# A change to a kernel

A Trainium2 kernel in raw Bass. Each change is traced through the code before it is run; then its result is given, and at the end why.

## The inputs

From the reference program:

~~~python
kernel_name = 'mk_decoder_preln_d1_seqx_r4_190f8e'
~~~

The reference program's inputs, by name, type and shape:

~~~text
x: float32 [64, 128, 256]
ctx_1024: float32 [64, 128, 256]
L0_attn_wq: float32 [256, 256]
L0_attn_bq: float32 [256]
L0_attn_wk: float32 [256, 256]
L0_attn_bk: float32 [256]
L0_attn_wv: float32 [256, 256]
L0_attn_bv: float32 [256]
L0_attn_wo: float32 [256, 256]
L0_attn_bo: float32 [256]
L0_ffn_gate_w: float32 [256, 8]
L0_ffn_w1: float32 [8, 256, 512]
L0_ffn_b1: float32 [8, 512]
L0_ffn_ln1_g: float32 [8, 512]
L0_ffn_ln1_b: float32 [8, 512]
L0_ffn_w2: float32 [8, 512, 256]
L0_ffn_b2: float32 [8, 256]
L0_ffn_ln_g: float32 [256]
L0_ffn_ln_b: float32 [256]
~~~

## The kernel

This version passes the check below. Parts that the changes do not touch are left out, as marked.

~~~python
from contextlib import ExitStack
import concourse.bass as bass
from concourse import mybir
F32 = mybir.dt.float32
BF16 = mybir.dt.bfloat16
I32 = mybir.dt.int32
U32 = mybir.dt.uint32
ALU = mybir.AluOpType
ACT = mybir.ActivationFunctionType
AX = mybir.AxisListType
P = 128
D = 256
KC = D // P
HEADS = 16
DK = D // HEADS
HC = HEADS // KC
ROW = D + 2
TOP = 10
MIN_TOP = 3
HU = HC * TOP
G = 8
# ... lines 22 to 24 left out
EPS = 1e-5
# ... lines 26 to 28 left out
PATH_UNROLL = 14
FREE = 16
ROWS = 16
def decoder_layer(nc, x, ctx_rows, ctx_cols, w_qkv, b_qv, b_k, w_o, b_o, gate_w, w1, b1, ln1_g, ln1_b,
                  w2, b2, ln_g, ln_b, out):
    B = x.shape[0]
    NG = B // G
# ... lines 36 to 47 left out
    with es:
# ... lines 49 to 51 left out
        def sem(name, start=0):
            phase.append(nc.alloc_semaphore(name=name))
            if start:
                nc.gpsimd.sem_inc(phase[-1], start)
            return phase[-1]
# ... lines 57 to 63 left out
        ident = sb("ident", [P, P])
        iota_f1 = sb("iota_f1", [P, P])
# ... lines 66 to 72 left out
        seq_rows = sb("seq_rows", [P, G, P], BF16)
        first_head = sb("first_head", [P, P], BF16)
        head_of_row = sb("head_of_row", [P, HEADS])
        neg_half = sb("neg_half", [P, P])
        before = sb("before", [P, P], BF16)
# ... lines 78 to 83 left out
        tile_expert = sb("tile_expert", [P, NS], I32)
        tile_addr = sb("tile_addr", [P, NS], I32)
        from_8 = sb("from_8", [P, G, EXPERTS])
# ... lines 87 to 92 stand in the diff
        def carver():
            at = [0]
            def carve(*shape, dt=F32, rows=P):
                n = 1
                for s in shape:
                    n *= s
                words = n if dt != BF16 else (n + 1) // 2
                v = arena[0:rows, at[0]:at[0] + words]
                at[0] += words
                assert at[0] <= ARENA, at[0]
                if dt != F32:
                    v = v.bitcast(dt)
                if len(shape) > 1:
                    names = "abcd"[:len(shape)]
                    v = v.rearrange(f"p ({' '.join(names)}) -> p {' '.join(names)}",
                                    **dict(zip(names, shape)))
                return v
# ... lines 110 to 112 left out
        with nc.Block() as block:
# ... lines 114 to 158 left out
            def _(dve):
                dve.wait_ge(made, 9)
                dve.tensor_reduce(head_of_row[:, :], ident[:, :].rearrange("p (s h) -> p h s", h=HEADS),
                                  AX.X, ALU.max).then_inc(sem("head_of_row_made"), 1)
        next_phase()
        carve = carver()
# ... lines 165 to 170 stand in the diff
        k_t = carve(G, KC, P)
        c1 = carve(G, D)
        c2 = carve(G, D)
        c3 = carve(G, D)
        sel = carve(G, KC * HU)
        q_sel = carve(G, KC * HU)
        a_t = carve(G, KC * HU)
# ... lines 178 to 184 stand in the diff
        b_k_sb = carve(KC)
        b_o_sb = carve(D)
        sum_q = carve(P)
        max_q = carve(P)
        mean_q = carve(P)
# ... lines 190 to 195 stand in the diff
        score = carve(P)
        score_t = carve(P)
        score_u = carve(P)
# ... lines 199 to 212 left out
        idx_cols = carve(KC, G, rows=HU)
        neg_max = carve(G, KC, rows=HU)
        e_sum = carve(G, KC, rows=HU)
        e_rec = carve(G, KC, rows=HU)
        BANKS = 4
        e_buf = carve(G, KC, P)
        o_sel = carve(G, KC, P)
# ... lines 220 to 231 stand in the diff
        stats_a, moments_a, rstd_a, xn_ready = sem("stats_a"), sem("moments_a"), sem("rstd_a"), sem("xn_ready")
        x_res_ready = sem("x_res_ready")
        xnt_psum, xnt_ready = sem("xnt_psum"), sem("xnt_ready")
        q_psum, q_ready = sem("q_psum"), sem("q_ready")
        v_psum, v_ready = sem("v_psum"), sem("v_ready")
        x_res_loaded = sem("x_res_loaded")
        kt_psum, kt_ready = sem("kt_psum"), sem("kt_ready")
        sum_q_done, max_q_done, mean_q_done = sem("sum_q_done"), sem("max_q_done"), sem("mean_q_done")
        centred, shifted, expd, squared = sem("centred"), sem("shifted"), sem("expd"), sem("squared")
        sum_sq_done, rec_e_done, sum_e_done = sem("sum_sq_done"), sem("rec_e_done"), sem("sum_e_done")
        prob_done, logp_done, plogp_done = sem("prob_done"), sem("logp_done"), sem("plogp_done")
        score_step = sem("score_step")
        l2_in_done, l2_done = sem("l2_in_done"), sem("l2_done")
        score_ready, score_psum = sem("score_ready"), sem("score_psum")
        top_step = sem("top_step")
        sample_var = sem("sample_var")
        eps_a, eps_b = sem("eps_a"), sem("eps_b")
        variance_ready, deviation_ready = sem("variance_ready"), sem("deviation_ready")
        factor_ready, keep_psum = sem("factor_ready"), sem("keep_psum")
        idx_rows_ready, idx_cols_psum, idx_cols_ready = (
            sem("idx_rows_ready"), sem("idx_cols_psum"), sem("idx_cols_ready"))
        sel_t_ready = sem("sel_t_ready")
        idx_psum, sel_ready = sem("idx_psum"), sem("sel_ready")
# ... lines 255 to 257 left out
        o_psum, e_rec_done, o_ready = sem("o_psum"), sem("e_rec_done"), sem("o_ready")
        mt_psum, mt_ready = sem("mt_psum"), sem("mt_ready")
        attn_psum, x1_ready = sem("attn_psum"), sem("x1_ready")
# ... lines 261 to 270 stand in the diff
                dve.bn_stats(stats[:, b, :], src(b)).then_inc(s_stats, 1)
            for b in range(G):
# ... lines 273 to 288 stand in the diff
                              dram[bass.ds(g * G + half * G // 2, G // 2)].rearrange(pattern, **(
                                  {"p": P} if "(" in pattern else {}))).then_inc(done, 16)
        def heads(t):
# ... lines 292 to 297 stand in the diff
                sp.dma_start(w_qkv_sb, w_qkv.rearrange("(c p) n -> p c n", p=P)).then_inc(weights_in, 16)
                sp.dma_start(w_o_sb, w_o.rearrange("(c p) n -> p c n", p=P)).then_inc(weights_in, 16)
                sp.dma_start(b_qv_sb, b_qv.partition_broadcast(P)).then_inc(weights_in, 16)
                sp.dma_start(b_o_sb, b_o.partition_broadcast(P)).then_inc(weights_in, 16)
# ... lines 302 to 360 stand in the diff
                            .then_inc(sample_var, 1)
# ... lines 362 to 382 stand in the diff
                    for b in range(G):
                        operands_and_bank(pe, g, b, ready, read)
                        for c in range(KC):
# ... lines 386 to 401 stand in the diff
                                ins = pe.matmul(bank(1, b)[:, c * HU:(c + 1) * HU], q_buf[:, b, c * P:(c + 1) * P],
                                                sel[:, b, c * HU:(c + 1) * HU], start=True, stop=True)
                            ins.then_inc(qs_psum, 1)
                    if f is not None:
                        project_rows(f, 0, xnt_ready, q_ready, q_psum)
                    if k is not None:
# ... lines 408 to 423 left out
                    if k is not None:
                        for b in range(G):
                            operands_and_bank(pe, k, b, e_ready, at_ready)
                            for c in range(KC):
                                ins = pe.transpose(bank(1, b)[:, c * HU:(c + 1) * HU], e_buf[0:HU, b, c, :],
                                                   ident[0:HU, 0:HU])
                            ins.then_inc(at_psum, 1)
                        for b in range(G):
                            operands_and_bank(pe, k, b, at_ready, o_ready)
                            for c in range(KC):
                                ins = pe.matmul(bank(1, b)[0:HU, c * P:(c + 1) * P],
# ... lines 435 to 443 stand in the diff
                            for c in range(KC):
                                ins = pe.matmul(bank(1, b)[:, c * P:(c + 1) * P], o_sel[0:HU, b, c, :],
                                                sel_t[:, b, c, :], start=True, stop=True)
                            ins.then_inc(mt_psum, 1)
                        for b in range(G):
                            operands_and_bank(pe, k, b, mt_ready, x1_ready)
                            for c in range(KC):
# ... lines 451 to 474 stand in the diff
                        pe.wait_ge(idx_rows_ready, f + 1)
                        for c in range(KC):
# ... lines 477 to 495 stand in the diff
                            for c in range(KC):
                                ins = act.activation(e_buf[0:HU, b, c, :], bank(1, b)[0:HU, c * P:(c + 1) * P],
                                                     ACT.Exp, bias=neg_max[:, b, c:c + 1],
                                                     accum_out=e_sum[:, b, c:c + 1])
                            ins.then_inc(e_ready, 1)
                    if f is not None:
                        for b in range(G):
                            act.wait_ge(kt_psum, f * G + (b + 1))
                            for c in range(KC):
                                ins = act.activation(k_t[:, b, c, :], bank(0, b)[:, c * P:(c + 1) * P],
                                                     ACT.Identity, bias=b_k_sb[:, c:c + 1])
                            ins.then_inc(kt_ready, 1)
                    if k is not None:
                        for b in range(G):
                            act.wait_ge(at_psum, k * G + (b + 1))
                            act.activation(a_t[:, b, :], bank(1, b)[:, 0:KC * HU], ACT.Copy).then_inc(at_ready, 1)
                    if f is not None:
                        act.wait_ge(centred, f + 1)
                        act.activation(c1, c1, ACT.Square).then_inc(squared, 1)
                        act.wait_ge(shifted, f + 1)
                        act.activation(c2, c2, ACT.Exp).then_inc(expd, 1)
                    if k is not None:
                        for b in range(G):
                            act.wait_ge(mt_psum, k * G + (b + 1))
                            act.activation(m_t[:, b, :, :].rearrange("p c n -> p (c n)"), bank(1, b), ACT.Copy)\
                               .then_inc(mt_ready, 1)
                    if f is not None:
# ... lines 523 to 528 stand in the diff
                            act.activation(e_buf[:, b, :, :].rearrange("p c n -> p (c n)"), bank(1, b),
                                           ACT.Square).then_inc(ynt_ready, 1)
                    if f is not None:
# ... lines 532 to 554 stand in the diff
                    def step(ins):
                        nonlocal n
# ... lines 557 to 559 left out
                    dve.wait_ge(score_psum, f + 1)
# ... lines 561 to 588 left out
                    dve.tensor_tensor(idx_rows, idx1.unsqueeze(1).to_broadcast([P, HEADS, TOP]),
                                      head_of_row[:, :].unsqueeze(2).to_broadcast([P, HEADS, TOP]), ALU.mult)\
                       .then_inc(idx_rows_ready, 1)
# ... lines 592 to 609 stand in the diff
                            dve.tensor_scalar(sel[:, b, :], bank(1, b)[:, 0:KC * HU], iota_p1[:, 0:1], None,
                                              ALU.is_equal).then_inc(sel_ready, 1)
                        for b in range(G):
                            dve.wait_ge(qs_psum, k * G + (b + 1))
# ... lines 614 to 621 stand in the diff
                            dve.tensor_reduce(neg_max[:, b, :],
                                              bank(1, b)[0:HU, :].rearrange("p (c n) -> p c n", c=KC),
                                              AX.X, ALU.max, negate=True).then_inc(max_ready, 1)
                    if f is not None:
                        dve.wait_ge(q_ready, f * G + G)
                        q = heads(q_buf)
                        dve.tensor_reduce(head_grid(sum_q), q, AX.X, ALU.add).then_inc(sum_q_done, 1)
# ... lines 629 to 634 stand in the diff
                        dve.wait_ge(e_rec_done, k + 1)
                        for b in range(G):
                            dve.wait_ge(o_psum, k * G + (b + 1))
                            for c in range(KC):
                                ins = dve.scalar_tensor_tensor(
                                    o_sel[0:HU, b, c, :], bank(1, b)[0:HU, c * P:(c + 1) * P],
                                    e_rec[:, b, c:c + 1], head_block2[:, :, :].rearrange("p h d -> p (h d)"),
# ... lines 642 to 690 stand in the diff
        upper = carve(P, P, rows=B)
        code = carve(P, P, dt=BF16, rows=B)
        junk = carve(P, 2, rows=B)
# ... lines 694 to 703 left out
        with nc.Block() as block:
# ... lines 705 to 710 left out
            def _(pool):
# ... lines 712 to 716 left out
                with pool.Fori(0, TURNS) as t:
                    pool.wait_ge(row_done, t * ROWS + ROWS + FREE)
                    apart(pool)
                    rows = bass.ds(t * ROWS, ROWS)
# ... lines 721 to 728 left out
            def _(act):
                with act.Fori(0, TURNS) as t:
# ... lines 731 to 733 left out
                    act.activation(flat, flat, ACT.Sign, scale=-1.0).then_inc(sem_sign, 1)
                    act.wait_ge(sem_sign, t + 1)
                    apart(act)
                    act.activation(flat, flat, ACT.Relu).then_inc(is_up_done, 1)
            @block.vector
            def _(dve):
# ... lines 740 to 755 left out
                for h in range(4):
                    rows = slice(h * P // 4, (h + 1) * P // 4)
# ... lines 758 to 763 left out
                    dve.scalar_tensor_tensor(code_flat[:, at], upper_flat[:, at], 1.0, code_flat[:, at],
                                             ALU.is_lt, ALU.mult).then_inc(gated_done, 1)
                    dve.wait_ge(gated_done, h + 1)
                    dve.tensor_tensor_scan(upper_flat[:, at], upper_flat[:, at], code_flat[:, at],
                                           0.0, ALU.mult, ALU.add).then_inc(scan_done, 1)
                dve.wait_ge(scan_done, 4)
                def follow(i, before_it):
# ... lines 771 to 773 left out
                    dve.scalar_tensor_tensor(
                        junk, iota_256[0:B, :].rearrange("p (j t) -> p j t", t=2), codes[:, at_col(i + 1)],
                        upper[:, at_row(i), :].unsqueeze(2).to_broadcast([B, P, 2]),
                        ALU.is_equal, ALU.mult, accum_out=codes[:, at_col(i)]).then_inc(path_step, 1)
# ... lines 778 to 783 left out
                done = (P - 1) % PATH_UNROLL
# ... lines 785 to 789 left out
        carve = carver()
# ... lines 791 to 799 left out
        rows = [carve(G, ROW) for _ in range(2)]
# ... lines 801 to 847 left out
        with nc.Block() as block:
            @block.sync
            def _(sp):
# ... lines 851 to 853 left out
                with sp.Fori(0, NG) as g:
                    seqs = bass.ds(g * G, G)
# ... lines 856 to 861 left out
                    sp.dma_start(x2_dram[seqs].rearrange("g p d -> p g d"), x2).then_inc(x2_stored, 16)
                sp.wait_ge(x2_stored, 16 * NG + FREE)
                sp.wait_ge(null_out, 16)
            @block.gpsimd
            def _(pool):
# ... lines 867 to 875 left out
                for t, src in ((b1_sb, b1), (g1_sb, ln1_g), (be1_sb, ln1_b), (b2_sb, b2)):
                    pool.dma_start(t, src.partition_broadcast(P)).then_inc(moe_weights_in, 16)
# ... lines 878 to 883 left out
                def group(g, first=False):
                    inverse_deviation(pool, g, moments_c, eps_c, rstd_c)
                    for k in range(2):
# ... lines 887 to 890 left out
                        pool.tensor_copy(rows[k][:, :, D + 1], pair_row[:, k, :]).then_inc(pair_rows_put, 1)
# ... lines 892 to 898 left out
                    for b in range(G):
                        for k in range(2):
                            pool.wait_ge(xf_copied, g * G + (b + 1))
                            apart(pool)
                            pool.indirect_dma_start(
                                out=slots[:, :],
                                out_offset=bass.IndirectOffsetOnAxis(ap=spot_i[:, k, b:b + 1], axis=0),
                                in_=rows[k][:, b, :], in_offset=None).then_inc(scattered[k][b], 16)
# ... lines 907 to 915 left out
                for k in range(2):
                    for b in range(G):
                        pool.wait_ge(scattered[k][b], 16 * NG)
                pool.wait_ge(moe_weights_in, 16 * (4 + 2 * EXPERTS))
            @block.tensor
            def _(pe):
                pe.transpose(ps[0][:, 0:B], codes[:, 1:P + 1], ident[0:B, 0:B]).then_inc(codes_psum, 1)
                pe.transpose(ps[1][:, 0:B], codes[:, 0:P], ident[0:B, 0:B]).then_inc(codes_psum, 1)
# ... lines 924 to 956 left out
            def _(act):
                def group(g, first=False):
# ... lines 959 to 962 left out
                    for b in range(G):
# ... lines 964 to 966 left out
                        act.activation(rows[1][:, b, 0:D], rows[0][:, b, 0:D], ACT.Copy).then_inc(xf_copied, 1)
# ... lines 968 to 973 left out
            def _(dve):
# ... lines 975 to 982 left out
                def group(g, first=False):
# ... lines 984 to 997 left out
                    layer_norm(dve, g, lambda b: x2[:, b, :], lambda b: rows[0][:, b, 0:D],
                               stats_c, moments_c, rstd_c, xf_ready,
                               before_tile=lambda b: dve.wait_ge(x2_ready, g * G + (b + 1 + FREE)))
# ... lines 1001 to 1011 left out
                    src = logits
                    for k in range(2):
# ... lines 1014 to 1018 left out
                        if k == 0:
                            step(dve.scalar_tensor_tensor(masked, hot[0], -3e38, logits, ALU.mult, ALU.add))
                            src = masked
# ... lines 1022 to 1072 left out
        carve = carver()
# ... lines 1074 to 1275 left out
        carve = carver()
# ... lines 1277 to 1295 left out
        with nc.Block() as block:
# ... lines 1297 to 1323 left out
            def _(act):
                with act.Fori(0, NG // SETS) as n:
                    for j in range(SETS):
# ... lines 1327 to 1330 left out
                        for b in range(G):
                            at = n * (SETS * G) + (j * G + b)
                            act.activation(xfc[:, b, :], res[j][:, b, :], ACT.Identity,
                                           bias=xf_scale[:, 1, bass.ds(at, 1)],
# ... lines 1335 to 1407 left out
~~~

## The check

Each version is built for the chip and then run in the instruction-level simulator with its race detector on. The run must end, and the outputs must be finite and agree with the reference within bounds. A version can fail by a data race, a semaphore race, a deadlock, NaN or inf, wrong values, a read of memory that it has not written, or a refusal by the build. The simulator fills memory that was never written with NaN and refuses most reads of bytes that still belong to an earlier tile.

## Change 1, to the kernel above

~~~diff
--- before.py
+++ after.py
@@ -87,6 +87,7 @@
         stats = sb("stats", [P, G, 6])
         moments = sb("moments", [P, G, 2])
         rstd = sb("rstd", [P, G])
+        norm = (stats, moments, rstd)
         exponents = sb("exponents", [P, G + 1])
         ARENA = 45200
         arena = sb("arena", [P, ARENA])
@@ -165,6 +166,7 @@
         x_in = carve(G, D)
         x_res = carve(G, D)
         xn = carve(G, D)
+        yn = carve(G, D)
         xn_t = carve(G, KC, P)
         q_buf = carve(G, D)
         v_buf = carve(G, D)
@@ -178,7 +180,7 @@
         sel_t = carve(G, KC, P, rows=HU)
         dist = carve(G, P)
         ctx_t = carve(G, KC, P)
-        ctx_sq = carve(G, KC, P)
+        ctx_row = carve(G, D)
         w_qkv_sb = carve(KC, 3 * D)
         w_o_sb = carve(KC, D)
         b_qv_sb = carve(2 * D)
@@ -190,6 +192,8 @@
         sum_sq = carve(P)
         sum_e = carve(P)
         rec_e = carve(P)
+        norm_next = (carve(G, 6), carve(G, 2), carve(G))
+        ctx_norm = carve(G)
         sum_pl = carve(P)
         mean_sq = carve(P)
         l2 = carve(P)
@@ -220,12 +224,12 @@
         m_t = carve(G, KC, P)
         def bank(side, b):
             return ps[side * BANKS + b % BANKS][:, 0:D]
-        def operands_and_bank(pe, g, b, ready, done):
+        def operands_and_bank(pe, g, b, ready, done, done_start=0):
             if b < BANKS:
                 pe.wait_ge(ready, g * G + (b + BANKS + 1))
             else:
                 pe.wait_ge(ready, g * G + (b + 1))
-                pe.wait_ge(done, g * G + (b - BANKS + 1))
+                pe.wait_ge(done, g * G + (b - BANKS + 1 + done_start))
         weights_in = sem("attn_weights_in")
         x_loaded, ctx_loaded = sem("x_loaded"), sem("ctx_loaded")
         x1_stored, dist_stored = sem("x1_stored", FREE), sem("dist_stored", FREE)
@@ -261,10 +265,11 @@
         stats_b, moments_b, rstd_b, yn_ready = (
             sem("stats_b"), sem("moments_b"), sem("rstd_b"), sem("yn_ready", FREE))
         ynt_psum, ynt_ready = sem("ynt_psum"), sem("ynt_ready")
-        ctx_sq_ready = sem("ctx_sq_ready")
+        norm_ready, ctx_row_loaded = sem("norm_ready", FREE), sem("ctx_row_loaded")
         sem_idx1 = sem("idx1_done")
-        dist_psum, dist_sq_ready, dist_ready = sem("dist_psum"), sem("dist_sq_ready"), sem("dist_ready", FREE)
-        def layer_norm(dve, g, src, dst, s_stats, s_mom, s_rstd, s_out, before_tile=None):
+        dist_psum, dist_sq_ready, dist_ready = sem("dist_psum"), sem("dist_sq_ready", FREE), sem("dist_ready", FREE)
+        def moments_of(dve, g, src, s_stats, s_mom, before_tile=None, norm=norm):
+            stats, moments, _ = norm
             for b in range(G):
                 if before_tile:
                     before_tile(b)
@@ -273,16 +278,22 @@
                 dve.wait_ge(s_stats, g * G + (b + 1))
                 apart(dve)
                 dve.bn_aggr(moments[:, b, :], stats[:, b, :]).then_inc(s_mom, 1)
+        def normalise(dve, g, src, dst, s_rstd, s_out, norm=norm):
+            _, moments, rstd = norm
             dve.wait_ge(s_rstd, g + 1)
             for b in range(G):
                 dve.tensor_scalar(dst(b), src(b), moments[:, b, 0:1], rstd[:, b:b + 1],
                                   ALU.subtract, ALU.mult).then_inc(s_out, 1)
-        def inverse_deviation(pool, g, s_mom, s_eps, s_rstd):
+        def layer_norm(dve, g, src, dst, s_stats, s_mom, s_rstd, s_out, before_tile):
+            moments_of(dve, g, src, s_stats, s_mom, before_tile)
+            normalise(dve, g, src, dst, s_rstd, s_out)
+        def inverse_deviation(pool, g, s_mom, s_eps, s_rstd, norm=norm):
+            _, moments, rstd = norm
             pool.wait_ge(s_mom, g * G + G)
             apart(pool)
-            pool.tensor_scalar(rstd[:, :], moments[:, :, 1], EPS, None, ALU.add).then_inc(s_eps, 1)
+            pool.tensor_scalar(rstd[:, 0:G], moments[:, :, 1], EPS, None, ALU.add).then_inc(s_eps, 1)
             pool.wait_ge(s_eps, g + 1)
-            pool.tensor_tensor(rstd[:, :], rstd[:, :], exponents[:, 0:G], ALU.pow).then_inc(s_rstd, 1)
+            pool.tensor_tensor(rstd[:, 0:G], rstd[:, 0:G], exponents[:, 0:G], ALU.pow).then_inc(s_rstd, 1)
         def load_group(eng, tile, dram, g, done, pattern="g p d -> p g d"):
             for half in range(2):
                 eng.dma_start(tile[:, half * G // 2:(half + 1) * G // 2],
@@ -292,6 +303,10 @@
             return t.rearrange("p g (h d) -> p g h d", h=HEADS)
         def per_head(t):
             return t.rearrange("p (g h) -> p g h", g=G).unsqueeze(3).to_broadcast([P, G, HEADS, DK])
+        def evacuate(eng, g, buf, bias, psum, done, seqs):
+            for b in seqs:
+                eng.wait_ge(psum, g * G + (b + 1))
+                eng.tensor_tensor(buf[:, b, :], bank(0, b), bias, ALU.add).then_inc(done, 1)
         with nc.Block() as block:
             @block.sync
             def _(sp):
@@ -302,59 +317,62 @@
                 with nc.allow_non_contiguous_dma(reason="256 biases, one per partition"):
                     sp.dma_start(b_k_sb, b_k.rearrange("(c p) -> p c", p=P)).then_inc(weights_in, 16)
                 load_group(sp, x_in, x, 0, x_loaded)
-                def turn(f, following, k):
+                def turn(k, n, following):
                     if k is not None:
                         sp.wait_ge(x1_stored, k * 16 + FREE)
                         apart(sp)
                         sp.wait_ge(yn_ready, k * G + FREE)
                         load_group(sp, x_res, x, k, x_res_loaded)
-                        sp.wait_ge(dist_ready, k * G + FREE)
+                        sp.wait_ge(norm_ready, k * G + FREE)
+                        load_group(sp, ctx_row, ctx_rows, k, ctx_row_loaded)
+                        sp.wait_ge(dist_ready, k + FREE)
                         load_group(sp, ctx_t, ctx_cols, k, ctx_loaded, "g (c p) n -> p g c n")
-                    if f is not None:
-                        sp.wait_ge(xn_ready, f * G + G)
+                    if n is not None:
+                        sp.wait_ge(xn_ready, n * G + G)
                         apart(sp)
                         load_group(sp, x_in, x, following, x_loaded)
                     if k is not None:
                         seqs = bass.ds(k * G, G)
                         sp.wait_ge(x1_ready, k * G + G)
                         sp.dma_start(x1_dram[seqs].rearrange("g p d -> p g d"), x_res).then_inc(x1_stored, 16)
-                        sp.wait_ge(dist_ready, k * G + (G + FREE))
+                        sp.wait_ge(dist_ready, k + (1 + FREE))
                         sp.dma_start(dist_dram[seqs].rearrange("g p d -> p g d"), dist)\
                           .then_inc(dist_stored, 16)
-                turn(0, 1 % NG, None)
-                with sp.Fori(0, NG - 1) as g:
-                    following = sp.snap((g + 2) % NG)
-                    turn(g + 1, following, g)
-                turn(None, None, NG - 1)
+                turn(None, 0, 1)
+                turn(None, 1, 2)
+                with sp.Fori(0, NG - 2) as g:
+                    following = sp.snap((g + 3) % NG)
+                    turn(g, g + 2, following)
+                turn(NG - 2, None, None)
+                turn(NG - 1, None, None)
                 sp.wait_ge(x_loaded, 32 * (NG + 1))
                 sp.wait_ge(x1_stored, 16 * NG + FREE)
                 sp.wait_ge(dist_stored, 16 * NG + FREE)
             @block.gpsimd
             def _(pool):
                 pool.wait_ge(weights_in, 16 * 5)
-                def turn(f, k):
-                    if f is not None:
-                        inverse_deviation(pool, f, moments_a, eps_a, rstd_a)
-                    if k is not None:
-                        pool.wait_ge(x_res_loaded, k * 32 + 32)
-                        pool.tensor_tensor(x_res, x_res, b_o_sb.unsqueeze(1).to_broadcast([P, G, D]), ALU.add)\
-                            .then_inc(x_res_ready, 1)
-                        pool.wait_ge(ctx_loaded, k * 32 + 32)
-                        pool.tensor_tensor(ctx_sq, ctx_t, ctx_t, ALU.mult).then_inc(ctx_sq_ready, 1)
+                def turn(f, k, n):
                     if f is not None:
                         q = heads(q_buf)
                         pool.wait_ge(mean_q_done, f + 1)
                         pool.tensor_tensor(heads(c1), q, per_head(mean_q), ALU.subtract).then_inc(centred, 1)
                         pool.wait_ge(max_q_done, f + 1)
                         pool.tensor_tensor(heads(c2), q, per_head(max_q), ALU.subtract).then_inc(shifted, 1)
+                    if n is not None:
+                        inverse_deviation(pool, n, moments_a, eps_a, rstd_a, norm_next)
+                    if k is not None:
+                        pool.wait_ge(x_res_loaded, k * 32 + 32)
+                        pool.tensor_tensor(x_res, x_res, b_o_sb.unsqueeze(1).to_broadcast([P, G, D]), ALU.add)\
+                            .then_inc(x_res_ready, 1)
+                    if f is not None:
                         pool.wait_ge(rec_e_done, f + 1)
                         pool.tensor_tensor(heads(c2), heads(c2), per_head(rec_e), ALU.mult).then_inc(prob_done, 1)
+                    if k is not None:
+                        inverse_deviation(pool, k, moments_b, eps_b, rstd_b)
+                    if f is not None:
                         pool.wait_ge(prob_done, f + 1)
                         pool.wait_ge(logp_done, f + 1)
                         pool.tensor_tensor(c3, c3, c2, ALU.mult).then_inc(plogp_done, 1)
-                    if k is not None:
-                        inverse_deviation(pool, k, moments_b, eps_b, rstd_b)
-                    if f is not None:
                         pool.wait_ge(variance_ready, f + 1)
                         apart(pool)
                         pool.tensor_scalar(t_dev, t_mom[:, 1:2], P / (P - 1), None, ALU.mult)\
@@ -362,21 +380,23 @@
                         pool.wait_ge(sample_var, f + 1)
                         pool.tensor_tensor(t_dev, t_dev, exponents[:, G:G + 1], ALU.pow)\
                             .then_inc(deviation_ready, 1)
-                turn(0, None)
-                with pool.Fori(0, NG - 1) as g:
-                    turn(g + 1, g)
-                turn(None, NG - 1)
+                turn(None, None, 0)
+                turn(0, None, 1)
+                with pool.Fori(0, NG - 2) as g:
+                    turn(g + 1, g, g + 2)
+                turn(NG - 1, NG - 2, None)
+                turn(None, NG - 1, None)
             @block.tensor
             def _(pe):
                 pe.wait_ge(weights_in, 16 * 5)
                 flat_idx = idx_rows.rearrange("p h u -> p (h u)")
-                def transposes(side, g, ready, head, read, done):
+                def transposes(side, g, rows, ready, head, read, done):
                     for b in range(G):
                         pe.wait_ge(ready, g * G + (b + 1 + head))
                         if b >= BANKS:
                             pe.wait_ge(read, g * G + (b - BANKS + 1))
                         for c in range(KC):
-                            ins = pe.transpose(bank(side, b)[:, c * P:(c + 1) * P], xn[:, b, c * P:(c + 1) * P],
+                            ins = pe.transpose(bank(side, b)[:, c * P:(c + 1) * P], rows[:, b, c * P:(c + 1) * P],
                                                ident[:, :])
                         ins.then_inc(done, 1)
                 def project_rows(g, column, ready, read, done):
@@ -386,16 +406,24 @@
                             ins = pe.matmul(bank(0, b), xn_t[:, b, c, :], w_qkv_sb[:, c, column:column + D],
                                             start=(c == 0), stop=(c == KC - 1))
                         ins.then_inc(done, 1)
-                def turn(f, k):
-                    if f is not None:
-                        transposes(0, f, xn_ready, 0, xnt_ready, xnt_psum)
-                    if k is not None:
-                        pe.wait_ge(idx_rows_ready, k + 1)
-                        for b in range(G):
-                            if b >= BANKS:
-                                pe.wait_ge(sel_ready, k * G + (b - BANKS + 1))
-                            pe.matmul(bank(1, b)[:, 0:KC * HU], seq_rows[:, b, :], flat_idx,
-                                      start=True, stop=True).then_inc(idx_psum, 1)
+                def distances(k, seqs):
+                    for b in seqs:
+                        operands_and_bank(pe, k, b, ynt_ready, dist_sq_ready, FREE)
+                        for c in range(KC):
+                            pe.matmul(bank(1, b)[:, 0:P], ctx_t[:, b, c, :], xn_t[:, b, c, :],
+                                      start=(c == 0), stop=False)
+                        for c in range(KC):
+                            ins = pe.matmul(bank(1, b)[:, 0:P], neg_half[:, :], e_buf[:, b, c, :],
+                                            start=False, stop=(c == KC - 1))
+                        ins.then_inc(dist_psum, 1)
+                def kept_queries(b):
+                    pe.matmul(bank(1, b)[:, 0:KC * HU], seq_rows[:, b, :], flat_idx,
+                              start=True, stop=True).then_inc(idx_psum, 1)
+                def turn(f, k, n):
+                    if k is not None:
+                        for b in range(BANKS, G):
+                            pe.wait_ge(sel_ready, k * G + (b - BANKS + 1))
+                            kept_queries(b)
                         for b in range(G):
                             operands_and_bank(pe, k, b, sel_ready, qs_ready)
                             for c in range(KC):
@@ -435,9 +463,6 @@
                                                 a_t[:, b, c * HU:(c + 1) * HU],
                                                 v_buf[:, b, c * P:(c + 1) * P], start=True, stop=True)
                             ins.then_inc(o_psum, 1)
-                    if f is not None:
-                        project_rows(f, D, kt_ready, v_ready, v_psum)
-                    if k is not None:
                         pe.wait_ge(sel_t_ready, k + 1)
                         for b in range(G):
                             operands_and_bank(pe, k, b, o_ready, mt_ready)
@@ -451,24 +476,19 @@
                                 ins = pe.matmul(bank(1, b), m_t[:, b, c, :], w_o_sb[:, c, :],
                                                 start=(c == 0), stop=(c == KC - 1))
                             ins.then_inc(attn_psum, 1)
-                        transposes(1, k, yn_ready, FREE, ynt_ready, ynt_psum)
-                        pe.wait_ge(ctx_sq_ready, k + 1)
-                        for b in range(G):
-                            operands_and_bank(pe, k, b, ynt_ready, dist_sq_ready)
-                            for c in range(KC):
-                                pe.matmul(bank(1, b)[:, P:P + 1], ctx_sq[:, b, c, :], neg_half[:, 0:1],
-                                          start=(c == 0), stop=(c == KC - 1))
-                            for c in range(KC):
-                                pe.matmul(bank(1, b)[:, 0:P], ctx_t[:, b, c, :], xn_t[:, b, c, :],
-                                          start=(c == 0), stop=False)
-                            for c in range(KC):
-                                ins = pe.matmul(bank(1, b)[:, 0:P], neg_half[:, :], e_buf[:, b, c, :],
-                                                start=False, stop=(c == KC - 1))
-                            ins.then_inc(dist_psum, 1)
+                    if f is not None:
+                        project_rows(f, D, kt_ready, v_ready, v_psum)
+                    if k is not None:
+                        transposes(1, k, yn, yn_ready, FREE, ynt_ready, ynt_psum)
+                        pe.wait_ge(ctx_loaded, k * 32 + 32)
+                        distances(k, range(BANKS))
                     if f is not None:
                         pe.wait_ge(v_ready, f * G + G)
                         pe.wait_ge(score_ready, f + 1)
                         pe.transpose(bank(0, 0)[:, 0:P], score, ident[:, :]).then_inc(score_psum, 1)
+                    if k is not None:
+                        distances(k, range(BANKS, G))
+                    if f is not None:
                         pe.wait_ge(factor_ready, f + 1)
                         pe.matmul(bank(0, 1)[:, 0:1], first_head[:, :], factor, start=True, stop=True)\
                           .then_inc(keep_psum, 1)
@@ -477,19 +497,23 @@
                             ins = pe.matmul(bank(0, 2)[0:HU, c * G:(c + 1) * G], flat_idx[:, c * HU:(c + 1) * HU],
                                             seq_rows[:, :, 0], start=True, stop=True)
                         ins.then_inc(idx_cols_psum, 1)
-                turn(0, None)
-                with pe.Fori(0, NG - 1) as g:
-                    turn(g + 1, g)
-                turn(None, NG - 1)
+                        if k is not None:
+                            pe.wait_ge(dist_sq_ready, k * G + (G + FREE))
+                        for b in range(BANKS):
+                            kept_queries(b)
+                        pe.wait_ge(idx_cols_ready, f + 1)
+                    if n is not None:
+                        transposes(0, n, xn, xn_ready, 0, xnt_ready, xnt_psum)
+                turn(None, None, 0)
+                turn(0, None, 1)
+                with pe.Fori(0, NG - 2) as g:
+                    turn(g + 1, g, g + 2)
+                turn(NG - 1, NG - 2, None)
+                turn(None, NG - 1, None)
             @block.scalar
             def _(act):
                 act.wait_ge(weights_in, 16 * 5)
-                def turn(f, k):
-                    if f is not None:
-                        for b in range(G):
-                            act.wait_ge(xnt_psum, f * G + (b + 1))
-                            act.activation(xn_t[:, b, :, :].rearrange("p c n -> p (c n)"), bank(0, b), ACT.Copy)\
-                               .then_inc(xnt_ready, 1)
+                def turn(f, k, n):
                     if k is not None:
                         for b in range(G):
                             act.wait_ge(max_ready, k * G + (b + 1))
@@ -523,6 +547,10 @@
                         act.wait_ge(prob_done, f + 1)
                         act.activation(c3, c2, ACT.Ln, bias=tiny[:, 0:1]).then_inc(logp_done, 1)
                     if k is not None:
+                        act.wait_ge(ctx_row_loaded, k * 32 + 32)
+                        for b in range(G):
+                            act.activation(ctx_row[:, b, :], ctx_row[:, b, :], ACT.Square,
+                                           accum_out=ctx_norm[:, b:b + 1]).then_inc(norm_ready, 1)
                         for b in range(G):
                             act.wait_ge(ynt_psum, k * G + (b + 1))
                             act.activation(xn_t[:, b, :, :].rearrange("p c n -> p (c n)"), bank(1, b), ACT.Copy)
@@ -532,23 +560,30 @@
                         act.wait_ge(l2_in_done, f + 1)
                         act.activation(l2, mean_sq, ACT.Sqrt).then_inc(l2_done, 1)
                     if k is not None:
+                        act.wait_ge(norm_ready, k * G + (G + FREE))
                         act.wait_ge(dist_stored, k * 16 + FREE)
                         for b in range(G):
-                            act.wait_ge(dist_sq_ready, k * G + (b + 1))
-                            act.activation(dist[:, b, :], dist[:, b, :], ACT.Sqrt, scale=-2.0)\
-                               .then_inc(dist_ready, 1)
-                turn(0, None)
-                with act.Fori(0, NG - 1) as g:
-                    turn(g + 1, g)
-                turn(None, NG - 1)
+                            act.wait_ge(dist_psum, k * G + (b + 1))
+                            act.activation(dist[:, b, :], bank(1, b)[:, 0:P], ACT.Relu,
+                                           bias=ctx_norm[:, b:b + 1], scale=-2.0).then_inc(dist_sq_ready, 1)
+                    if n is not None:
+                        for b in range(G):
+                            act.wait_ge(xnt_psum, n * G + (b + 1))
+                            act.activation(xn_t[:, b, :, :].rearrange("p c n -> p (c n)"), bank(0, b), ACT.Copy)\
+                               .then_inc(xnt_ready, 1)
+                    if k is not None:
+                        act.wait_ge(dist_sq_ready, k * G + (G + FREE))
+                        act.activation(dist, dist, ACT.Sqrt).then_inc(dist_ready, 1)
+                turn(None, None, 0)
+                turn(0, None, 1)
+                with act.Fori(0, NG - 2) as g:
+                    turn(g + 1, g, g + 2)
+                turn(NG - 1, NG - 2, None)
+                turn(None, NG - 1, None)
             @block.vector
             def _(dve):
                 dve.wait_ge(weights_in, 16 * 5)
                 head_grid = lambda t: t.rearrange("p (g h) -> p g h", g=G)
-                def evacuate(g, buf, bias, psum, done):
-                    for b in range(G):
-                        dve.wait_ge(psum, g * G + (b + 1))
-                        dve.tensor_tensor(buf[:, b, :], bank(0, b), bias, ALU.add).then_inc(done, 1)
                 def top_queries(f):
                     TS = 13
                     n = 0
@@ -592,18 +627,7 @@
                     dve.wait_ge(idx_cols_psum, f + 1)
                     dve.tensor_copy(idx_cols, bank(0, 2)[0:HU, 0:KC * G].rearrange("p (c g) -> p c g", c=KC))\
                        .then_inc(idx_cols_ready, 1)
-                    dve.wait_ge(idx_cols_ready, f + 1)
-                    for c in range(KC):
-                        ins = dve.tensor_tensor(sel_t[:, :, c, :],
-                                                iota_f1[0:HU, :].unsqueeze(1).to_broadcast([HU, G, P]),
-                                                idx_cols[:, c, :].unsqueeze(2).to_broadcast([HU, G, P]),
-                                                ALU.is_equal)
-                    ins.then_inc(sel_t_ready, 1)
-                def turn(f, k):
-                    if f is not None:
-                        dve.wait_ge(x_loaded, f * 32 + 32)
-                        layer_norm(dve, f, lambda b: x_in[:, b, :], lambda b: xn[:, b, :],
-                                   stats_a, moments_a, rstd_a, xn_ready)
+                def turn(f, k, n):
                     if k is not None:
                         for b in range(G):
                             dve.wait_ge(idx_psum, k * G + (b + 1))
@@ -614,8 +638,15 @@
                             dve.tensor_tensor(q_sel[:, b, :], bank(1, b)[:, 0:KC * HU],
                                               head_block[:, :, :, :].rearrange("p c h u -> p (c h u)"),
                                               ALU.mult).then_inc(qs_ready, 1)
-                    if f is not None:
-                        evacuate(f, q_buf, b_qv_sb[:, 0:D], q_psum, q_ready)
+                        dve.wait_ge(idx_cols_ready, k + 1)
+                        for c in range(KC):
+                            ins = dve.tensor_tensor(sel_t[:, :, c, :],
+                                                    iota_f1[0:HU, :].unsqueeze(1).to_broadcast([HU, G, P]),
+                                                    idx_cols[:, c, :].unsqueeze(2).to_broadcast([HU, G, P]),
+                                                    ALU.is_equal)
+                        ins.then_inc(sel_t_ready, 1)
+                    if f is not None:
+                        evacuate(dve, f, q_buf, b_qv_sb[:, 0:D], q_psum, q_ready, range(G))
                     if k is not None:
                         for b in range(G):
                             dve.wait_ge(s_psum, k * G + (b + 1))
@@ -629,6 +660,9 @@
                         dve.wait_ge(sum_q_done, f + 1)
                         dve.tensor_scalar(mean_q, sum_q, 1.0 / DK, None, ALU.mult).then_inc(mean_q_done, 1)
                         dve.tensor_reduce(head_grid(max_q), q, AX.X, ALU.max).then_inc(max_q_done, 1)
+                    if n is not None:
+                        dve.wait_ge(x_loaded, n * 32 + 32)
+                        moments_of(dve, n, lambda b: x_in[:, b, :], stats_a, moments_a, norm=norm_next)
                     if k is not None:
                         dve.wait_ge(e_ready, k * G + G)
                         dve.reciprocal(e_rec, e_sum).then_inc(e_rec_done, 1)
@@ -642,49 +676,50 @@
                                     ALU.mult, ALU.mult)
                             ins.then_inc(o_ready, 1)
                     if f is not None:
-                        evacuate(f, v_buf, b_qv_sb[:, D:2 * D], v_psum, v_ready)
-                        dve.wait_ge(squared, f + 1)
-                        dve.tensor_reduce(head_grid(sum_sq), heads(c1), AX.X, ALU.add).then_inc(sum_sq_done, 1)
                         dve.wait_ge(expd, f + 1)
                         dve.tensor_reduce(head_grid(sum_e), heads(c2), AX.X, ALU.add).then_inc(sum_e_done, 1)
                         dve.wait_ge(sum_e_done, f + 1)
                         dve.reciprocal(rec_e, sum_e).then_inc(rec_e_done, 1)
+                    if k is not None:
+                        dve.wait_ge(x_res_ready, k + 1)
+                        for b in range(G):
+                            dve.wait_ge(attn_psum, k * G + (b + 1))
+                            dve.tensor_tensor(x_res[:, b, :], x_res[:, b, :], bank(1, b), ALU.add)\
+                               .then_inc(x1_ready, 1)
+                        moments_of(dve, k, lambda b: x_res[:, b, :], stats_b, moments_b,
+                                   before_tile=lambda b: dve.wait_ge(x1_ready, k * G + (b + 1)))
+                    if f is not None:
+                        evacuate(dve, f, v_buf, b_qv_sb[:, D:2 * D], v_psum, v_ready, range(G))
+                    if k is not None:
+                        normalise(dve, k, lambda b: x_res[:, b, :], lambda b: yn[:, b, :], rstd_b, yn_ready)
+                    if f is not None:
+                        dve.wait_ge(squared, f + 1)
+                        dve.tensor_reduce(head_grid(sum_sq), heads(c1), AX.X, ALU.add).then_inc(sum_sq_done, 1)
                         dve.wait_ge(mean_q_done, f + 1)
                         dve.scalar_tensor_tensor(mean_sq, mean_q, float(DK), mean_q, ALU.mult, ALU.mult)\
                            .then_inc(score_step, 1)
                         dve.wait_ge(score_step, f * 3 + 1)
                         dve.wait_ge(sum_sq_done, f + 1)
                         dve.tensor_tensor(mean_sq, mean_sq, sum_sq, ALU.add).then_inc(l2_in_done, 1)
-                    if k is not None:
-                        dve.wait_ge(x_res_ready, k + 1)
-                        for b in range(G):
-                            dve.wait_ge(attn_psum, k * G + (b + 1))
-                            dve.tensor_tensor(x_res[:, b, :], x_res[:, b, :], bank(1, b), ALU.add)\
-                               .then_inc(x1_ready, 1)
-                        layer_norm(dve, k, lambda b: x_res[:, b, :], lambda b: xn[:, b, :],
-                                   stats_b, moments_b, rstd_b, yn_ready,
-                                   before_tile=lambda b: dve.wait_ge(x1_ready, k * G + (b + 1)))
-                    if f is not None:
+                    if f is not None:
+                        dve.wait_ge(plogp_done, f + 1)
+                        dve.tensor_reduce(head_grid(sum_pl), heads(c3), AX.X, ALU.add).then_inc(score_step, 1)
                         dve.wait_ge(l2_done, f + 1)
                         dve.scalar_tensor_tensor(score, sum_sq, 0.4 / (DK - 1), l2, ALU.mult, ALU.add)\
                            .then_inc(score_step, 1)
-                        dve.wait_ge(plogp_done, f + 1)
-                        dve.tensor_reduce(head_grid(sum_pl), heads(c3), AX.X, ALU.add).then_inc(score_step, 1)
                         dve.wait_ge(score_step, f * 3 + 3)
                         dve.scalar_tensor_tensor(score, sum_pl, -0.6, score, ALU.mult, ALU.add)\
                            .then_inc(score_ready, 1)
-                    if k is not None:
-                        dve.wait_ge(dist_stored, k * 16 + FREE)
-                        for b in range(G):
-                            dve.wait_ge(dist_psum, k * G + (b + 1))
-                            dve.tensor_scalar(dist[:, b, :], bank(1, b)[:, 0:P], bank(1, b)[:, P:P + 1], 0.0,
-                                              ALU.add, ALU.min).then_inc(dist_sq_ready, 1)
-                    if f is not None:
                         top_queries(f)
-                turn(0, None)
-                with dve.Fori(0, NG - 1) as g:
-                    turn(g + 1, g)
-                turn(None, NG - 1)
+                    if n is not None:
+                        normalise(dve, n, lambda b: x_in[:, b, :], lambda b: xn[:, b, :], rstd_a, xn_ready,
+                                  norm_next)
+                turn(None, None, 0)
+                turn(0, None, 1)
+                with dve.Fori(0, NG - 2) as g:
+                    turn(g + 1, g, g + 2)
+                turn(NG - 1, NG - 2, None)
+                turn(None, NG - 1, None)
         next_phase()
         carve = carver()
         cost = carve(P + 1, P + 1, rows=B)
~~~

### Trace

1. Hunks in order.
 - `norm = (stats, moments, rstd)` names existing tiles.
 - `yn = carve(G, D)`, `ctx_row` in place of `ctx_sq`, and `norm_next` and `ctx_norm` alter the arena.
 - `operands_and_bank` gains `done_start`.
 - Semaphores: `norm_ready` (starts at FREE) and `ctx_row_loaded` replace `ctx_sq_ready`; `dist_sq_ready` now starts at FREE.
 - `layer_norm` splits into `moments_of` and `normalise`; `evacuate` is hoisted.
 - SP, Pool, PE, ACT and DVE turns become (f, k, n), with n = f+1 = k+2.
 - PE: `distances` loses its norm column; `kept_queries` 0..3 move to the end of turn f; `transposes(0, n)` come last.
 - ACT: row squares with accumulation, `Relu` out of PSUM, one `Sqrt` per group.
 - DVE: `sel_t` moves to turn k; the distance evacuation goes away.

2. Arena. The growth is `yn` 2048 + `norm_next` 48+16+8 + `ctx_norm` 8 = 2128 words; `ctx_row` equals `ctx_sq` at 2048. With HU = 80:
 - x_in, x_res, xn, yn, xn_t, q, v, k_t: 16384.
 - c1..c3: 6144, making 22528.
 - sel, q_sel, a_t: 3840, making 26368.
 - sel_t, dist, ctx_t, ctx_row: 7168, making 33536.
 - Weights and biases: 1536+512+512+2+256, making 36354.
 - Twelve P-wide vectors: 1536, making 37890.
 - Norm tiles: 80, making 37970.
 - Four small ones: 64, making 38034.
 - e_buf, o_sel, m_t: 6144, making 44178.

 That leaves 1022 words (4088 bytes) for lines 199 to 212, which are left out. The uses show `idx_rows` at 160 elements plus small items such as `idx1` and `t_mom`. The printed lines show no overflow, but the exact total cannot be formed.

3. Loads of x. Before the turns, group 0 is loaded. `turn(None, 0, 1)` waits `xn_ready` 8 and loads group 1; `turn(None, 1, 2)` waits 16 and loads group 2. At g = 0 SP waits 24 and loads 3. At g = NG-3 it waits NG*8 and loads group 0. That is NG+1 groups, matching `x_loaded, 32 * (NG + 1)`. Only one group is in flight, so DVE's `n * 32 + 32` cannot be filled by another load. Does the `xn_ready` wait hold back something the turn needs? `x_res`, `ctx_row` and `ctx_t` are issued before it; the stores after it are needed only by turn k+1. No cycle arises there.

4. Early `kept_queries`. In turn f PE waits `idx_rows_ready, f + 1`, then writes banks (1,0..3). Does ACT still read those banks? `pe.wait_ge(dist_sq_ready, k * G + (G + FREE))` covers all eight `Relu` reads; for k = 0 it is 24 = 16+8. For f = 0 there is no k and side 1 is untouched. In the next turn b = 4 waits `sel_ready` k*8+1, b = 7 waits k*8+4. `idx_psum` gains 4+4 per group, matching DVE's `k * G + (b + 1)`. `idx_rows` is rewritten in `top_queries` only after DVE has waited for all eight. That closes it.

5. Side 0. `transposes(0, n)` reuses banks (0,0..3) holding the score transpose, keep and idx_cols. Their last DVE read precedes `idx_cols_ready`, because the copy waits `idx_cols_psum` after the earlier steps; PE's new `pe.wait_ge(idx_cols_ready, f + 1)` covers it. Bank (0,3) was last read by the v evacuation, closed by `pe.wait_ge(v_ready, f * G + G)`.

6. `xn_t` serves both x and yn. ACT writes n's copy at the end of the turn after `xnt_psum`, which PE raises after all of `distances(k)`. In the next turn the q, k and v projections read it; v now precedes `transposes(1, k, yn, ...)`. The Trainium skill's TensorE page has matmuls completing in program order, so ACT's `ynt_psum` wait means v's reads are over. Could v wait on DVE in a circle? PE needs `v_ready` f*8+1 for b = 4; DVE evacuates v after the attention adds, whose `attn_psum` PE raised earlier. DVE's `normalise(k)` follows, with `rstd_b` from Pool. No circle.

7. Distances. b = 0..3 wait `ynt_ready` up to k*8+8, so banks (1,4..7) and (1,0..3) are all evacuated. b = 4 waits `dist_sq_ready` k*8+1+16, raised by `Relu` of b = 0. The score transpose sits between the halves: `score_ready` needs `l2_done`, which ACT gives before the `Relu` loop, from `l2_in_done`, which DVE gives after `squared`. It also needs `plogp_done`: Pool multiplies after `logp_done`, issued by ACT before the yn copies. DVE's `score_step` counts are f*3+1 then f*3+3, unchanged in total. PE can continue.

8. Is the new formula the same? PSUM holds c·y − |y|²/2 with context rows on partitions. `Relu` with `scale=-2.0` and `bias=ctx_norm[:, b:b + 1]` gives |c|² − 2c·y + |y|², clipped at 0; the old form was sqrt(−2·min(psum − |c|²/2, 0)). Equal. The squares read `ctx_rows` in "g p d", row on partition; this assumes `ctx_rows` holds the rows that `ctx_cols` holds transposed, as named. Its layout is prepared outside the printed lines.

9. `ctx_norm` and `ctx_row`. ACT waits `ctx_row_loaded` k*32+32, squares in place, then waits `norm_ready` k*8+24 before using the bias, so the same-engine read is ordered. SP reloads only at `norm_ready` k*8+16, meaning all earlier squares. The next writes to `ctx_norm` follow ACT's wait on `dist_sq_ready` of all eight `Relu`s. ScalarE reading PSUM with a per-partition pointer bias is legal under the Trainium skill's ScalarE page.

10. `dist`. `Relu` waits `dist_stored` k*16+16; `Sqrt` waits `dist_sq_ready` k*8+24; `dist_ready` rises by 1 to k+17; SP stores on `k + (1 + FREE)` and reloads `ctx_t` on `k + FREE`. PE's wait `ctx_loaded, k * 32 + 32` now stands explicitly in place of the removed `ctx_sq_ready`. Consistent.

11. Normalisation state. `moments_of(n)` uses `norm_next`, and `k` uses `norm`, so the overlap does not collide. Pool's `rstd` for n waits `moments_a` n*8+8, which DVE issues after `normalise(n-1)` has read the old one. `normalise` waits `rstd_a`, raised after all `bn_aggr`, so the scalar reads are ordered. `yn` is rewritten in turn k after DVE waited `idx_psum` of group k, which PE raises after the earlier `transposes(1, ...)`. `xn` is likewise covered by `q_psum`.

12. `sel_t` in turn k waits `idx_cols_ready, k + 1`; `idx_cols` is rewritten later in that same DVE turn. PE read the old `sel_t` before raising `attn_psum` of k-1, which DVE has waited on. `layer_norm` now requires `before_tile`; the printed later call passes it, and any other call is left out.

13. Pool and the tail. Pool's order centred, shifted, `inverse_deviation(n)`, x_res, rec_e, `inverse_deviation(k)`, c3 matches DVE's order max_q, `moments_of(n)`, rec_e, `moments_of(k)`. The last turns (NG-1, NG-2, None) and (None, NG-1, None) find queries 0..3 already issued by f = NG-1, and 4..7 follow.

14. Weighing: no ordering or value fault is found. The riskiest access is the early `kept_queries` write into banks ACT still drains, closed by `pe.wait_ge(dist_sq_ready, k * G + (G + FREE))`. The unformed arena remainder and the unseen layout of `ctx_rows` remain as doubt. The forecast is a pass.

Verdict before the run: it passes the check (chance of passing: 83 in 100).

### Result

The version passed the check.

## Why change 1 passed

A near version failed with a data race:

~~~text
RaceCondition: Single-core race (core 0)
READ(arena) without proper synchronization with prior op WRITE(arena) that updates ctx_loaded to 16, but this READ only waited on ctx_loaded >= 0. The prior op is SDMA packets on HWDGE queue of SP (qSPDynamicHW) engines 0,1,2,3,4,5,6,7,8,9,10,11,12,13,14,15 (#15 on engine 0).
[cut]
~~~

From that version to this one (the hunks that bear on the fault; 12 others are left out):

~~~diff
--- before.py
+++ after.py
@@ -402,4 +407,14 @@
                                             start=(c == 0), stop=(c == KC - 1))
                         ins.then_inc(done, 1)
+                def distances(k, seqs):
+                    for b in seqs:
+                        operands_and_bank(pe, k, b, ynt_ready, dist_sq_ready, FREE)
+                        for c in range(KC):
+                            pe.matmul(bank(1, b)[:, 0:P], ctx_t[:, b, c, :], xn_t[:, b, c, :],
+                                      start=(c == 0), stop=False)
+                        for c in range(KC):
+                            ins = pe.matmul(bank(1, b)[:, 0:P], neg_half[:, :], e_buf[:, b, c, :],
+                                            start=False, stop=(c == KC - 1))
+                        ins.then_inc(dist_psum, 1)
                 def kept_queries(b):
                     pe.matmul(bank(1, b)[:, 0:KC * HU], seq_rows[:, b, :], flat_idx,
@@ -464,18 +479,14 @@
                     if f is not None:
                         project_rows(f, D, kt_ready, v_ready, v_psum)
+                    if k is not None:
+                        transposes(1, k, yn, yn_ready, FREE, ynt_ready, ynt_psum)
+                        pe.wait_ge(ctx_loaded, k * 32 + 32)
+                        distances(k, range(BANKS))
+                    if f is not None:
                         pe.wait_ge(v_ready, f * G + G)
                         pe.wait_ge(score_ready, f + 1)
                         pe.transpose(bank(0, 0)[:, 0:P], score, ident[:, :]).then_inc(score_psum, 1)
                     if k is not None:
-                        transposes(1, k, yn, yn_ready, FREE, ynt_ready, ynt_psum)
-                        for b in range(G):
-                            operands_and_bank(pe, k, b, ynt_ready, dist_sq_ready, FREE)
-                            for c in range(KC):
-                                pe.matmul(bank(1, b)[:, 0:P], ctx_t[:, b, c, :], xn_t[:, b, c, :],
-                                          start=(c == 0), stop=False)
-                            for c in range(KC):
-                                ins = pe.matmul(bank(1, b)[:, 0:P], neg_half[:, :], e_buf[:, b, c, :],
-                                                start=False, stop=(c == KC - 1))
-                            ins.then_inc(dist_psum, 1)
+                        distances(k, range(BANKS, G))
                     if f is not None:
                         pe.wait_ge(factor_ready, f + 1)
~~~

The easiest place to break is PE's read of `ctx_t`. The old kernel had PE ordered behind the load indirectly: Pool waited `pool.wait_ge(ctx_loaded, k * 32 + 32)`, squared `ctx_t`, and PE waited `ctx_sq_ready`. The change deletes the squaring, the semaphore and with them that chain. Row norms now come from `ctx_row` under `ctx_row_loaded`, which says nothing of `ctx_t`.

The passing version puts `pe.wait_ge(ctx_loaded, k * 32 + 32)` directly before `distances(k, range(BANKS))`. Each group's load is two halves of 16, so 32 more per group means both have landed. The Trainium skill's DMA page says that only the full count shows the data landed.

The near version went from `transposes(1, k, ...)` to the distance matmuls without that wait. Its message reports an arena read against an SP load that brings `ctx_loaded` to 16, while the read "only waited on ctx_loaded >= 0". The message does not name the reader; it is likely the matmul with `ctx_t[:, b, c, :]`, the only printed reader left. The deciding rule, a read must be ordered behind the load's completion, here by a wait for the full semaphore count or through a chain as in the old kernel, rests on the message and the DMA page.

The reload is safe too: SP waits `dist_ready` at `k + FREE`, after the previous group's Sqrt, hence after its matmuls.

On a chip. No chip run of this version is shown, and a pass in the simulator leaves that open.

The trace in hindsight. The forecast was right. Step 10 decided it: it saw that `ctx_loaded, k * 32 + 32` replaces the removed `ctx_sq_ready`, the line the near version lacked. Step 14 ranked the early `kept_queries` write as riskier; that access is also closed, by `dist_sq_ready` at k*8+24, but the near run does not test it.

Steps 1, 7 and 13 hold small false statements, none of which bears on the verdict. Step 1 gives SP's turn as (f, k, n), but the code has `def turn(k, n, following):` there and no f. Step 7 names banks (1,4..7), but `b % BANKS` leaves only banks (1,0..3) on that side, which sequences 4..7 share; its wait still covers both uses. Step 13 says that both last turns find queries issued by f = NG-1, but the turn (NG-1, NG-2, None) uses those issued by f = NG-2 and itself issues those for NG-1. The arena sum recounts to 44178 words with 1022 left, and the x loads to NG+1 groups.

Step 2 rested on left-out carves and step 8 on the unseen preparation of `ctx_rows`; the pass settles both for the simulator's check. Step 12 leaned on `layer_norm` calls that may lie in left-out lines.

To carry over. When a change deletes a block whose completion semaphore stood between a DMA load and another engine's read, check that each remaining reader of that buffer waits on the load's own semaphore at the full count for both halves, or on a semaphore raised only after such a wait.
